# Transformer layer: ALiBi causal attention, then a mixture-of-experts feed-forward block

A Trainium2 kernel in raw Bass, and a series of changes to it. Each change is traced through the code, then its result is given.

The kernel runs three phases on five engine streams: normalisation with the QKV projection, attention over 8 steps of four heads each, and the output projection with the gated expert network. The first and third phases loop over 4 chunks of 512 tokens; attention is pipelined, so that the maxima of one step run beside the scores of the step before it. The sync engine moves activations between DRAM and SBUF, the tensor engine accumulates in the eight banks of `ps`, and the scalar, vector and gpsimd engines do the rest. Ordering between engines is by explicit semaphores, with most thresholds computed from the chunk or step number. Buffers such as `qk_out`, `v_out`, `att` and `y_c` are reused, and each reuse waits on the count of the DMAs that read them.

## The inputs

The reference program's inputs, by name, type and shape:

~~~text
L0_attn_hidden_states: float32 [2, 1024, 512]
L0_attn_w_qkv: float32 [512, 1536]
L0_attn_b_qkv: float32 [1536]
L0_attn_w_proj: float32 [512, 512]
L0_attn_b_proj: float32 [512]
L0_ffn_gate_w: float32 [8, 512]
L0_ffn_w1: float32 [8, 352, 512]
L0_ffn_w2: float32 [8, 512, 352]
L0_ffn_w3: float32 [8, 352, 512]
L0_ffn_sw1: float32 [352, 512]
L0_ffn_sw2: float32 [512, 352]
L0_ffn_sw3: float32 [352, 512]
L0_ffn_expert_bias: float32 [8]
~~~

## The kernel

This version passes the check below. Parts that the changes do not touch are left out, as marked.

~~~python
import math
from contextlib import ExitStack
import numpy as np
import concourse.bass as bass
from concourse import mybir
F32 = mybir.dt.float32
F32R = mybir.dt.float32r
BF16 = mybir.dt.bfloat16
U32 = mybir.dt.uint32
ALU = mybir.AluOpType
ACT = mybir.ActivationFunctionType
P = 128
B, S, D = 2, 1024, 512
HEADS, HD = 16, 32
GROUPS = HEADS // 4
STEPS = B * GROUPS
DC = D // P
CH = 512
HALVES = S // CH
CHUNKS = B * HALVES
TT = CH // P
QT = S // P
HID = 352
MT = 3
MROWS = [128, 128, HID - 256]
E = 8
EPS = 1e-5
MASKED = -1e30
QMID = 256
def slopes():
    start = 2.0 ** (-2.0 ** (-(math.log2(HEADS) - 3)))
    return np.array([start * start ** i for i in range(HEADS)], np.float32)
# ... lines 33 to 52 left out
    def __init__(self, sem, per_turn):
        self.sem, self.per_turn, self.n, self.base = sem, per_turn, 0, 0
    def turn(self, index):
        assert self.n in (0, self.per_turn), self.n
        self.base, self.n = index * self.per_turn, 0
    def post(self, ins):
        ins.then_inc(self.sem, 1)
        self.n += 1
    @property
    def count(self):
        return self.base + self.n
    def link(self, eng, ins):
        self.post(ins)
        eng.wait_ge(self.sem, self.count)
SCORE_UNITS = [(pair, qc, j) for pair in range(2) for qc in range(2) for j in range(4 * qc + 4)]
MAX_UNITS = [(h, i) for h in range(4) for i in range(QT)]
NS, NM = len(SCORE_UNITS), len(MAX_UNITS)
MAX_BY = 20
def max_units_at(v):
    return range(NM * v // MAX_BY, NM * (v + 1) // MAX_BY) if v < MAX_BY else range(0)
def group_of(v):
    pair, qc, _ = SCORE_UNITS[v]
    return 2 * pair + qc
GROUP_END = {v: group_of(v) for v in range(NS) if v == NS - 1 or group_of(v + 1) != group_of(v)}
C_UNITS = [("gate",), ("scores",), ("spread", 0)] + [("hidden", -1, m) for m in range(MT)]
for _e in range(E):
    C_UNITS += ([("spread", _e + 1)] if _e + 1 < E else []) + [("hidden", _e, m) for m in range(MT)]
C_SLOT = {u: n % 2 for n, u in enumerate(C_UNITS)}
C_TURN = {u: sum(1 for w in C_UNITS[:n] if C_SLOT[w] == n % 2) for n, u in enumerate(C_UNITS)}
C_TURNS = [sum(1 for u in C_UNITS if C_SLOT[u] == s) for s in range(2)]
A_CHAIN = 3
C_CHAIN = 18
def build(nc, x_in, wqkv, bqk, bv, wp, bp, gate, w1, w3, w2, sw1, sw3, sw2, eb,
          rel, pos, slp_in, ident_in, future_in, sel_in, iota_in, out):
    ctx = ExitStack()
    with ctx:
        def sem(name):
            return ctx.enter_context(nc.semaphore(name))
        def place(stack, name, shape, dt):
            return stack.enter_context(nc.sbuf_tensor(name, shape, dt))
        qk_d = nc.dram_tensor("qk_split", (STEPS, 2, 2, P, S), F32, kind="Internal").ap()
        v_d = nc.dram_tensor("v_rows", (STEPS, S, P), F32, kind="Internal").ap()
        att_d = nc.dram_tensor("attended", (STEPS, P, S), F32, kind="Internal").ap()
# ... lines 96 to 171 left out
        ps = ctx.enter_context(nc.psum_tensor("ps", [P, 8, 512], F32))
# ... lines 173 to 239 left out
        def wait_alone(eng, sem, value):
            eng.wait_ge(sem, value)
            eng.sem_inc(waited_alone, 1)
        @block.sync
        def _(sp):
            sp.dma_start(ident[:, :], ident_in).then_inc(consts_in, 16)
            wq = wqkv.rearrange("(d p) n -> p d n", p=P)
            def load_x(b, half):
                sp.dma_start(x_a[:, half, :, :],
                             x_in[b, half * CH:(half + 1) * CH, :].rearrange("(t p) n -> p t n", p=P)
                             ).then_inc(ax_in[half], 16)
# ... lines 251 to 253 left out
                             ).then_inc(wraw_in[third], 16)
            load_x(0, 1)
            sp.dma_start(bqk_a[:, :], bqk).then_inc(consts_in, 16)
            sp.dma_start(bv_a[:, :], bv).then_inc(consts_in, 16)
            sp.wait_ge(w_lo_done, 1)
            sp.dma_start(wraw[:, 0, :, :], wq[:, :, 2 * D:3 * D]).then_inc(wraw_in[0], 16)
            with sp.Fori(0, B) as b:
                for half in range(HALVES):
                    c = b * HALVES + half
                    wait_alone(sp, a_xn, c + 1)
                    load_x((b + 1) % B, half)
                    for g in range(12):
                        slot = g % 4
                        sp.wait_ge(a_ev, c * 12 + g + 1)
                        if g < 8:
                            sp.dma_start(
                                qk_d[b * GROUPS + g % 4, g // 4, :, :, half * CH:(half + 1) * CH]
                                .rearrange("l p n -> p l n"),
                                qk_out[:, slot, :, :].bitcast(F32)).then_inc(qk_stored[slot], 16)
                        else:
                            row = half * CH + slot * P
                            for hg in range(GROUPS):
                                sp.dma_start(v_d[b * GROUPS + hg, row:row + P, :],
                                             v_out[:, slot, hg * P:(hg + 1) * P]
                                             ).then_inc(v_stored[slot], 16)
            for half in range(HALVES):
                sp.wait_ge(ax_in[half], 16 * (B + 1))
            for s in range(4):
                sp.wait_ge(qk_stored[s], 16 * 2 * CHUNKS)
                sp.wait_ge(v_stored[s], 16 * GROUPS * CHUNKS)
            sp.dma_start(rel_b[:, :], rel).then_inc(b_tab, 16)
            sp.dma_start(pos_b[:, :], pos).then_inc(b_tab, 16)
            def load_pair(it, par, pair):
                if not (isinstance(it, int) and it < 2):
                    sp.wait_ge(b_pv, (it - 2) * NS + (pair + 1) * NS // 2)
                heads = slice(2 * pair, 2 * pair + 2)
                for t, dst, halves in ((0, q_st[par], (0, 1, 0)), (1, k_st[par], (0, 0, 1))):
                    for r, l in enumerate(halves):
                        sp.dma_start(dst[HD * r:HD * (r + 1), heads, :].bitcast(F32),
                                     qk_d[it, t, l, 64 * pair:64 * (pair + 1), :]
                                     .rearrange("(h d) n -> d h n", d=HD)).then_inc(b_in[par][pair], 16)
                for h in range(2 * pair, 2 * pair + 2):
                    sp.dma_start(v_st[par][:, :, h, 0:HD],
                                 v_d[it, :, h * HD:(h + 1) * HD].rearrange("(j p) d -> p j d", p=P)
                                 ).then_inc(b_in[par][pair], 16)
                if pair == 0:
                    sp.dma_start(slp[par][:, :], slp_in[it % GROUPS]).then_inc(b_in[par][0], 16)
            def store_rows(it, par):
                if isinstance(it, int) and it == 0:
                    sp.wait_ge(b_rows_init, 1)
                sp.wait_ge(b_shhi, it + 1)
                sp.dma_start(q_st[par][96:97, :, :].bitcast(F32).rearrange("p h (i n) -> p (h i) n", n=P),
                             shift_hi[:, :].bitcast(F32)).then_inc(b_rows, 16)
                sp.wait_ge(b_shlo, it + 1)
                sp.dma_start(q_st[par][97:98, :, :].bitcast(F32).rearrange("p h (i n) -> p (h i) n", n=P),
                             shift_lo[:, :].bitcast(F32)).then_inc(b_rows, 16)
            def store_att(it, par):
                sp.wait_ge(b_att, 4 * it + 4)
                sp.dma_start(att_d[it], att[par][:, :]).then_inc(att_stored[par], 16)
            def sp_step(it, par, more=True, maxima=True, scores=True):
                if more:
                    load_pair(it + 1, 1 - par, 0)
                if maxima:
                    store_rows(it, par)
                if scores:
                    store_att(it - 1, 1 - par)
                if more:
                    load_pair(it + 1, 1 - par, 1)
            sp.wait_ge(b_init, 1)
            load_pair(0, 0, 0)
            load_pair(0, 0, 1)
            sp_step(0, 0, scores=False)
            sp_step(1, 1)
            with sp.Fori(1, STEPS // 2 - 1) as n:
                sp_step(2 * n, 0)
                sp_step(2 * n + 1, 1)
            sp_step(STEPS - 2, 0)
            sp_step(STEPS - 1, 1, more=False)
            sp_step(STEPS, 0, more=False, maxima=False)
            for n in range(2):
                sp.wait_ge(att_stored[n], 16 * STEPS // 2)
            att_rows = att_d.rearrange("(b g) p n -> b p g n", b=B)
            def load_att(b, half):
                sp.dma_start(att_c[:, :, :], att_rows[b, :, :, half * CH:(half + 1) * CH]
                             ).then_inc(c_att, 16)
            def load_tokens(b, half):
                sp.dma_start(x_c[:, :, :],
                             x_in[b, half * CH:(half + 1) * CH, :].rearrange("(t p) n -> p t n", p=P)
                             ).then_inc(c_x, 16)
# ... lines 343 to 347 left out
            sp.dma_start(y_c[:, :, 0:HID], sw3.rearrange("(d p) n -> p d n", p=P)).then_inc(c_sraw[1], 16)
            sp.dma_start(g_c[:, :, :], sw2.rearrange("m p n -> p m n")).then_inc(c_sraw[2], 16)
            sp.dma_start(gate_c[:, :, :], gate).then_inc(c_w, 16)
            sp.dma_start(eb_c[:, :], eb).then_inc(c_w, 16)
            sp.dma_start(iota_c[:, :], iota_in).then_inc(c_w, 16)
            sp.dma_start(sel_c[:, :, :], sel_in).then_inc(c_w, 16)
            with sp.Fori(0, B) as b:
                for half in range(HALVES):
                    c = b * HALVES + half
                    after = (b, 1) if half == 0 else ((b + 1) % B, 0)
                    wait_alone(sp, c_proj, c + 1)
                    load_att(*after)
                    wait_alone(sp, c_out, c + 1)
                    sp.dma_start(out[b, half * CH:(half + 1) * CH, :].rearrange("(t p) n -> p t n", p=P),
                                 y_c[:, :, :]).then_inc(c_stored, 16)
                    load_tokens(*after)
            sp.wait_ge(c_stored, 16 * CHUNKS)
            sp.wait_ge(c_att, 16 * (CHUNKS + 1))
            sp.wait_ge(c_x, 16 * (CHUNKS + 1))
        @block.gpsimd
        def _(pool):
            pool.dma_start(future[:, :], future_in).then_inc(mask_in, 16)
            for e in range(E):
                pool.dma_start(w13r[:, e, 0, :, :], w1[e].rearrange("(d p) n -> p d n", p=P)
                               ).then_inc(routed_in, 16)
                pool.dma_start(w13r[:, e, 1, :, :], w3[e].rearrange("(d p) n -> p d n", p=P)
                               ).then_inc(routed_in, 16)
                pool.dma_start(w2r[:, e, :, :], w2[e].rearrange("m p n -> p m n")
                               ).then_inc(routed_in, 16)
            for s in range(4):
                pool.wait_ge(qk_stored[s], 16 * 2 * CHUNKS)
                pool.wait_ge(v_stored[s], 16 * GROUPS * CHUNKS)
            for n in range(2):
                last = pool.memset(v_st[n][:, :, :, :], 1.0)
            last.then_inc(b_init, 1)
            pool.wait_ge(b_tab, 32)
            def tables(it, par, n):
                pool.wait_ge(b_in[par][0], 9 * 16 * (n + 1))
                if not (isinstance(it, int) and it < 2):
                    wait_alone(pool, b_exp, 2 * NS * (it - 1))
                for h in range(4):
                    last = pool.tensor_scalar(key_bias[par][:, h, :], pos_b[:, 0:8],
                                              slp[par][:, h:h + 1], None, ALU.mult)
                last.then_inc(b_kbias, 1)
                for h in range(4):
                    if not (isinstance(it, int) and it == 0 and h < 2):
                        wait_alone(pool, b_max, (it * 4 + h - 1) * QT)
                    pool.tensor_scalar(alibi[:, h % 2, :], rel_b[:, :], slp[par][:, h:h + 1], None,
                                       ALU.mult).then_inc(b_alibi, 1)
            tables(0, 0, 0)
            pool.wait_ge(b_alibi, 4)
            for n in range(2):
                pool.memset(q_st[n][96:128, :, :].bitcast(F32), 0.0)
                last = pool.memset(k_st[n][96:128, :, :].bitcast(F32), 1.0)
            last.then_inc(b_rows_init, 1)
            pool.wait_ge(b_rows_init, 1)
            tables(1, 1, 0)
            with pool.Fori(1, STEPS // 2) as n:
                tables(2 * n, 0, n)
                tables(2 * n + 1, 1, n)
            pool.wait_ge(routed_in, 16 * 3 * E)
        @block.scalar
        def _(act):
            def split_w(third):
                act.wait_ge(wraw_in[third % 2], 16 * (third // 2 + 1))
                act.copy(wqkv_hi[:, :, third * D:(third + 1) * D], wraw[:, third % 2, :, :]
                         ).then_inc(w_hi_done, 1)
            act.wait_ge(consts_in, 48)
            act.copy(identb[:, :], ident[:, :]).then_inc(consts_b, 1)
            for third in range(3):
                split_w(third)
            with act.Fori(0, B) as b:
                for half in range(HALVES):
                    c = b * HALVES + half
                    act.wait_ge(a_var, c + 1)
                    act.activation(std_a[:, :], var_a[:, :], ACT.Sqrt).then_inc(a_std, 1)
                    for d in range(DC):
                        act.wait_ge(a_tr, c * DC + d + 1)
                        act.copy(xT_hi_a[:, d, :], ps[:, d, :]).then_inc(a_xhi, 1)
                    for g in range(8):
                        act.wait_ge(a_mm, c * 12 + g + 1)
                        if g >= 4:
                            act.wait_ge(qk_stored[g % 4], (c * 2 + 1) * 16)
                        act.activation(qk_out[:, g % 4, 0, :], ps[:, 4 + g % 4, :], ACT.Identity,
                                       bias=bqk_a[:, g:g + 1]).then_inc(a_hi, 1)
                    for slot in range(4):
                        act.wait_ge(qk_stored[slot], (c + 1) * 32)
            def exps(it, par, v):
                pair, qc, j = SCORE_UNITS[v]
                q0 = max(P * j, CH * qc)
                width = CH * (qc + 1) - q0
                if v == 0:
                    act.wait_ge(b_kbias, it + 1)
                for e in range(2):
                    act.wait_ge(b_st, (it * NS + v) * 2 + e + 1)
                    if e == 0 and not (v < 3 and isinstance(it, int) and it == 0):
                        act.wait_ge(b_pv, it * NS + (v - 2))
                    act.activation(probs[:, v % 3, e, 0:width], ps[:, 4 + e, 0:width], ACT.Exp,
                                   bias=key_bias[par][:, 2 * pair + e, j - 4 * qc + 4:j - 4 * qc + 5],
                                   scale=1.0 / HD).then_inc(b_exp, 1)
            def shift_rows(it):
                act.wait_ge(b_shT, it + 1)
                if not (isinstance(it, int) and it == 0):
                    act.wait_ge(b_rows, 32 * it)
                act.copy(shift_hi[:, :], ps[0:4 * QT, 0, 0:P]).then_inc(b_shhi, 1)
            def act_step(it, par, maxima=True, scores=True):
                for v in range(NS):
                    if scores:
                        exps(it - 1, 1 - par, v)
                    if v == MAX_BY + 1 and maxima:
                        shift_rows(it)
            act_step(0, 0, scores=False)
            act_step(1, 1)
            with act.Fori(1, STEPS // 2) as n:
                act_step(2 * n, 0)
                act_step(2 * n + 1, 1)
            act_step(STEPS, 0, maxima=False)
            act.wait_ge(c_sraw[0], 16)
            act.copy(s13_hi[:, 0, :, :], xT[:, :, 0:HID]).then_inc(c_shi, 1)
            act.wait_ge(c_sraw[1], 16)
            act.copy(s13_hi[:, 1, :, :], y_c[:, :, 0:HID]).then_inc(c_shi, 1)
            act.wait_ge(c_sraw[2], 16)
            act.copy(s2_hi[:, :, :], g_c[:, :, :]).then_inc(c_shi, 1)
            with act.Fori(0, B) as b:
                for half in range(HALVES):
                    c = b * HALVES + half
                    for k in range(2):
                        act.wait_ge(c_var, c * 3 + k + 1)
                        act.activation(std_c[:, :], var_c[:, :], ACT.Sqrt).then_inc(c_std, 1)
                    act.wait_ge(c_slo, 3)
# ... lines 478 to 481 left out
                    for n, u in enumerate(C_UNITS):
# ... lines 483 to 485 left out
                        if u[0] == "gate":
                            act.activation(sc_c[:, :, :],
                                           ps[:, bank, 0:TT * E].rearrange("p (t e) -> p t e", e=E),
                                           ACT.Sigmoid).then_inc(c_free[slot], 1)
                        elif u[0] == "scores":
                            act.copy(scT_c[:, :], ps[0:E, bank, :]).then_inc(c_free[slot], 1)
                        elif u[0] == "hidden":
                            _, e, m = u
# ... lines 494 to 501 left out
                        if u == ("hidden", 0, 0):
                            for m in range(MT):
                                w = ("hidden", -1, m)
                                act.wait_ge(c_free[C_SLOT[w]], c * C_TURNS[C_SLOT[w]] + C_TURN[w] + 1)
                                act.copy(g_hi[0:MROWS[m], m, :], g_c[0:MROWS[m], m, :]).then_inc(c_ghi, 1)
                    act.wait_ge(c_var, c * 3 + 3)
                    act.activation(std_c[:, :], var_c[:, :], ACT.Sqrt).then_inc(c_std, 1)
        @block.vector
        def _(dve):
# ... lines 511 to 513 left out
            def norm_a(c, b, half):
                ca.turn(c)
                dve.wait_ge(ax_in[half], 16 * (b + 1))
                for t in range(TT):
                    last = dve.bn_stats(st_a[:, t, :], x_a[:, half, t, :])
                ca.post(last)
                wait_alone(dve, a_chain, ca.count)
                for t in range(TT):
                    last = dve.bn_aggr(mv_a[:, t, :], st_a[:, t, :])
                ca.link(dve, last)
                dve.tensor_scalar(var_a[:, :], mv_a[:, :, 1], EPS, None, ALU.add).then_inc(a_var, 1)
                dve.wait_ge(a_std, c + 1)
                ca.link(dve, dve.reciprocal(rstd_a[:, :], std_a[:, :]))
                for t in range(TT):
                    last = dve.tensor_scalar(xn_a[:, t, :], x_a[:, half, t, :], mv_a[:, t, 0:1],
                                             rstd_a[:, t:t + 1], ALU.subtract, ALU.mult)
                last.then_inc(a_xn, 1)
            def split_w(third):
                dve.wait_ge(w_hi_done, third + 1)
                dve.tensor_tensor(wqkv_lo[:, :, third * D:(third + 1) * D], wraw[:, third % 2, :, :],
                                  wqkv_hi[:, :, third * D:(third + 1) * D], ALU.subtract
                                  ).then_inc(w_lo_done, 1)
            for third in range(3):
                split_w(third)
            with dve.Fori(0, B) as b:
                for half in range(HALVES):
                    c = b * HALVES + half
                    norm_a(c, b, half)
                    for d in range(DC):
                        dve.wait_ge(a_xhi, c * DC + d + 1)
                        dve.tensor_tensor(xT_lo_a[:, d, :], ps[:, d, :], xT_hi_a[:, d, :],
                                          ALU.subtract).then_inc(a_xlo, 1)
                    for g in range(12):
                        slot = g % 4
                        if g < 8:
                            dve.wait_ge(a_hi, c * 8 + g + 1)
                            dve.scalar_tensor_tensor(
                                out=qk_out[:, slot, 1, :], in0=ps[:, 4 + slot, :],
                                scalar=bqk_a[:, g:g + 1], in1=qk_out[:, slot, 0, :],
                                op0=ALU.add, op1=ALU.subtract).then_inc(a_ev, 1)
                        else:
                            dve.wait_ge(a_mm, c * 12 + g + 1)
                            if half:
                                dve.wait_ge(v_stored[slot], 16 * GROUPS * c)
                            dve.tensor_tensor(v_out[:, slot, :], ps[:, 4 + slot, :], bv_a[:, :],
                                              ALU.add).then_inc(a_ev, 1)
                for slot in range(4):
                    dve.wait_ge(v_stored[slot], 16 * GROUPS * HALVES * (b + 1))
            for s in range(4):
                dve.wait_ge(qk_stored[s], 16 * 2 * CHUNKS)
                dve.wait_ge(v_stored[s], 16 * GROUPS * CHUNKS)
            dve.wait_ge(b_tab, 32)
            def row_max(it, u):
                h, i = MAX_UNITS[u]
# ... lines 568 to 577 left out
                    biased[:, u % 2, 0:width],
                    ps[:, bank:bank + 2, :].rearrange("p a b -> p (a b)")[:, 0:width],
                    alibi[:, h % 2, S - width:S], 1.0, -3e38, ALU.add, ALU.max,
                    rowmax[:, h, i:i + 1]).then_inc(b_max, 1)
            def shifts(it, par):
                dve.wait_ge(b_max, it * NM + NM)
                if not (isinstance(it, int) and it == 0):
                    dve.wait_ge(b_shT, it)
                for h in range(4):
                    last = dve.scalar_tensor_tensor(
                        out=shift[:, h, :], in0=pos_b[:, 8:16], scalar=slp[par][:, h:h + 1],
                        in1=rowmax[:, h, :], op0=ALU.mult, op1=ALU.subtract)
                last.then_inc(b_shift, 1)
            def shift_low(it):
                dve.wait_ge(b_shhi, it + 1)
                dve.tensor_tensor(shift_lo[:, :], ps[0:4 * QT, 0, 0:P], shift_hi[:, :], ALU.subtract
                                  ).then_inc(b_shlo, 1)
            def normalise(it, par, v, n):
                g = GROUP_END[v]
                pair, qc = divmod(g, 2)
                bank = 6 + g % 2
                dve.wait_ge(b_pv, it * NS + v + 1)
                if g == 2 and not (isinstance(it, int) and it == 0):
                    dve.wait_ge(att_stored[1 - par], 16 * (n + par))
                if not (isinstance(it, int) and it == 0 and g < 2):
                    dve.wait_ge(b_att, it * 4 + g - 1)
                dve.reciprocal(rsum[:, g % 2, :], ps[:, bank, :]).then_inc(b_rec, 1)
                dve.wait_ge(b_rec, it * 4 + g + 1)
                for e in range(2):
                    h = 2 * pair + e
                    last = dve.tensor_tensor(att[par][HD * h:HD * (h + 1), qc * CH:(qc + 1) * CH],
                                             ps[64 * e:64 * e + HD, bank, :],
                                             rsum[64 * e + HD:64 * e + 2 * HD, g % 2, :], ALU.mult)
                last.then_inc(b_att, 1)
            def dve_step(it, par, n, maxima=True, scores=True):
                for v in range(NS):
                    if maxima:
                        for u in max_units_at(v):
                            row_max(it, u)
                        if v == MAX_BY:
                            shifts(it, par)
                        if v == MAX_BY + 1:
                            shift_low(it)
                    if scores and v - 2 in GROUP_END:
                        normalise(it - 1, 1 - par, v - 2, n)
                if scores:
                    normalise(it - 1, 1 - par, NS - 1, n)
            dve_step(0, 0, 0, scores=False)
            dve_step(1, 1, 0)
            with dve.Fori(1, STEPS // 2) as n:
                dve_step(2 * n, 0, n - 1)
                dve_step(2 * n + 1, 1, n)
            dve_step(STEPS, 0, STEPS // 2 - 1, maxima=False)
            for n in range(2):
                dve.wait_ge(att_stored[n], 16 * STEPS // 2)
            dve.wait_ge(c_shi, 1)
            dve.tensor_tensor(s13_lo[:, 0, :, :], xT[:, :, 0:HID], s13_hi[:, 0, :, :],
# ... lines 635 to 643 left out
            def stats(c, k, src):
                for t in range(TT):
                    last = dve.bn_stats(st_c[:, t, :], src(t))
                cc.post(last)
                wait_alone(dve, c_chain, cc.count)
                for t in range(TT):
                    last = dve.bn_aggr(mv_c[:, t, :], st_c[:, t, :])
                cc.link(dve, last)
                dve.tensor_scalar(var_c[:, :], mv_c[:, :, 1], EPS, None, ALU.add).then_inc(c_var, 1)
                dve.wait_ge(c_std, c * 3 + k + 1)
                cc.link(dve, dve.reciprocal(rstd_c[:, :], std_c[:, :]))
            def normed(t, dst, src):
                return dve.tensor_scalar(dst, src, mv_c[:, t, 0:1], rstd_c[:, t:t + 1],
                                         ALU.subtract, ALU.mult)
            with dve.Fori(0, B) as b:
                for half in range(HALVES):
                    c = b * HALVES + half
                    cc.turn(c)
                    dve.wait_ge(c_proj, c + 1)
                    for t in range(TT):
                        last = dve.tensor_tensor(y_c[:, t, :], ps[:, t, :], bp_c[:, :], ALU.add)
                    cc.link(dve, last)
                    stats(c, 0, lambda t: y_c[:, t, :])
                    for t in range(TT):
                        last = normed(t, y_c[:, t, :], y_c[:, t, :])
                    cc.link(dve, last)
# ... lines 670 to 681 left out
                    u = ("gate",)
                    dve.wait_ge(c_free[C_SLOT[u]], c * C_TURNS[C_SLOT[u]] + C_TURN[u] + 1)
                    for t in range(TT):
                        last = dve.tensor_tensor(scb_c[:, t, :], sc_c[:, t, :], eb_c[:, :], ALU.add)
                    cc.post(last)
                    wait_alone(dve, c_chain, cc.count)
                    for t in range(TT):
                        last = dve.max(top_c[:, t, :], scb_c[:, t, :])
# ... lines 690 to 706 left out
                    for n, u in enumerate(C_UNITS):
# ... lines 708 to 719 left out
                        elif u[0] == "hidden":
# ... lines 721 to 730 left out
                            dve.tensor_tensor(dst, silu[0:r, t % 2, :], ps[0:r, bank + 1, :],
                                              ALU.mult).then_inc(c_free[slot], 1)
                        if u == ("hidden", 0, 0):
                            for m in range(MT):
# ... lines 735 to 740 left out
                    for t in range(TT):
                        last = normed(t, y_c[:, t, :], ps[:, t, :])
                    last.then_inc(c_y, 1)
                    dve.wait_ge(c_y, c + 1)
                    for t in range(TT):
                        last = dve.tensor_tensor(y_c[:, t, :], y_c[:, t, :], x_c[:, t, :], ALU.add)
                    last.then_inc(c_out, 1)
                    dve.wait_ge(c_stored, 16 * (c + 1))
        @block.tensor
        def _(pe):
            def split_product(dst, terms, start=True, stop=True):
                for n, (lhsT, rhs) in enumerate(terms):
                    last = pe.matmul(dst, lhsT, rhs, start=start and n == 0,
                                     stop=stop and n == len(terms) - 1)
                return last
            pe.wait_ge(consts_in, 48)
            with pe.Fori(0, B) as b:
                for half in range(HALVES):
                    c = b * HALVES + half
                    pe.wait_ge(a_xn, c + 1)
                    for d in range(DC):
                        for t in range(TT):
                            last = pe.transpose(ps[:, d, t * P:(t + 1) * P],
                                                xn_a[:, t, d * P:(d + 1) * P], ident[:, :])
                        last.then_inc(a_tr, 1)
                    pe.wait_ge(a_xlo, (c + 1) * DC)
                    for g in range(12):
                        if g % 4 == 0 and half == 0:
                            pe.wait_ge(w_lo_done, g // 4 + 1)
                        if g >= 4:
                            pe.wait_ge(a_ev, c * 12 + g - 3)
                        terms = []
                        for d in range(DC):
                            if g < 8:
                                hi, lo = (w[:, d, g * P:(g + 1) * P] for w in (wqkv_hi, wqkv_lo))
                                terms += [(hi, xT_hi_a[:, d, :]), (hi, xT_lo_a[:, d, :]),
                                          (lo, xT_hi_a[:, d, :])]
                            else:
                                t = g - 8
                                hi, lo = (w[:, d, t * P:(t + 1) * P] for w in (xT_hi_a, xT_lo_a))
                                terms += [(hi, wqkv_hi[:, d, 2 * D:]), (hi, wqkv_lo[:, d, 2 * D:]),
                                          (lo, wqkv_hi[:, d, 2 * D:])]
                        split_product(ps[:, 4 + g % 4, :], terms).then_inc(a_mm, 1)
            pe.wait_ge(a_ev, 12 * CHUNKS)
            pe.wait_ge(consts_b, 1)
            pe.wait_ge(mask_in, 16)
            def max_scores(it, u, par):
                h, i = MAX_UNITS[u]
                width = P * (i + 1)
                if u == 0 and not (isinstance(it, int) and it == 0):
                    pe.wait_ge(b_shlo, it)
                if not (u < 2 and isinstance(it, int) and it == 0):
                    pe.wait_ge(b_max, it * NM + (u - 1))
                for c in range(0, width, 512):
                    w = min(512, width - c)
                    last = pe.matmul(ps[:, 2 * (u % 2) + c // 512, 0:w],
# ... lines 797 to 813 left out
            def values_of(it, v, par):
                pair, qc, j = SCORE_UNITS[v]
                g = group_of(v)
                q0 = max(P * j, CH * qc)
                width = CH * (qc + 1) - q0
                if j == 0 and not (g < 2 and isinstance(it, int) and it == 0):
                    pe.wait_ge(b_att, it * 4 + (g - 1))
                for e in range(2):
                    pe.wait_ge(b_exp, (it * NS + v) * 2 + e + 1)
                    last = pe.matmul(ps[64 * e:64 * (e + 1), 6 + g % 2, q0 - CH * qc:CH],
                                     v_st[par][:, j, 2 * pair + e, :],
                                     probs[:, v % 3, e, 0:width],
                                     start=j == 0, stop=j == 4 * qc + 3)
                last.then_inc(b_pv, 1)
            def pe_step(it, par, n, maxima=True, scores=True):
                if scores:
                    pe.wait_ge(b_rows, 32 * it)
                for v in range(NS):
                    if scores:
                        scores_of(it - 1, v, 1 - par)
                    if maxima:
                        for u in max_units_at(v):
                            if u == 0:
                                pe.wait_ge(b_in[par][0], 9 * 16 * (n + 1))
                            if u == NM // 2:
                                pe.wait_ge(b_in[par][1], 8 * 16 * (n + 1))
                            max_scores(it, u, par)
                    if scores and v:
                        values_of(it - 1, v - 1, 1 - par)
                    if maxima and v == MAX_BY + 1:
                        pe.wait_ge(b_shift, it + 1)
                        pe.transpose(ps[0:4 * QT, 0, 0:P],
                                     shift[:, :, :].rearrange("p h i -> p (h i)"), ident[:, :]
                                     ).then_inc(b_shT, 1)
                if scores:
                    values_of(it - 1, NS - 1, 1 - par)
            pe_step(0, 0, 0, scores=False)
            pe_step(1, 1, 0)
            with pe.Fori(1, STEPS // 2) as n:
                pe_step(2 * n, 0, n)
                pe_step(2 * n + 1, 1, n)
            pe_step(STEPS, 0, None, maxima=False)
            pe.wait_ge(b_att, 4 * STEPS)
            pe.wait_ge(c_w, 96)
            def down(c, e):
                if e < 0:
                    pe.wait_ge(c_glo, (c + 1) * MT)
                else:
                    u = ("hidden", e, MT - 1)
                    pe.wait_ge(c_free[C_SLOT[u]], c * C_TURNS[C_SLOT[u]] + C_TURN[u] + 1)
                    u = ("hidden", e, MT - 2)
                    pe.wait_ge(c_free[C_SLOT[u]], c * C_TURNS[C_SLOT[u]] + C_TURN[u] + 1)
                for t in range(TT):
                    tok = slice(t * P, (t + 1) * P)
                    for m in range(MT):
                        r = MROWS[m]
                        if e < 0:
                            last = split_product(
                                ps[:, t, :],
                                [(g_hi[0:r, m, tok], s2_hi[0:r, m, :]),
                                 (g_hi[0:r, m, tok], s2_lo[0:r, m, :]),
                                 (g_lo[0:r, m, tok], s2_hi[0:r, m, :])], start=m == 0, stop=False)
                        else:
                            last = pe.matmul(ps[:, t, :], gr[0:r, e % 2, m, tok], w2r[0:r, e, m, :],
                                             start=False, stop=e == E - 1 and m == MT - 1)
                last.then_inc(c_down, 1)
            with pe.Fori(0, B) as b:
                for half in range(HALVES):
                    c = b * HALVES + half
                    pe.wait_ge(c_att, 16 * (c + 1))
                    for t in range(TT):
                        for g in range(GROUPS):
                            last = pe.matmul(ps[:, t, :], att_c[:, g, t * P:(t + 1) * P],
                                             wp_c[:, g, :], start=g == 0, stop=g == GROUPS - 1)
                    last.then_inc(c_proj, 1)
                    pe.wait_ge(c_xn, c + 1)
                    for d in range(DC):
                        for t in range(TT):
                            last = pe.transpose(ps[:, d, t * P:(t + 1) * P],
                                                y_c[:, t, d * P:(d + 1) * P], ident[:, :])
                        last.then_inc(c_tr, 1)
                    for n, u in enumerate(C_UNITS):
                        slot = C_SLOT[u]
                        bank = 4 + 2 * slot
                        if C_TURN[u]:
                            pe.wait_ge(c_free[slot], c * C_TURNS[slot] + C_TURN[u])
                        if u[0] == "gate":
                            pe.wait_ge(c_xT, (c + 1) * DC)
                            for t in range(TT):
                                for d in range(DC):
                                    last = pe.matmul(ps[:, bank, t * E:(t + 1) * E],
                                                     xT[:, d, t * P:(t + 1) * P], gate_c[:, d, :],
# ... lines 906 to 911 left out
                        elif u[0] == "spread":
                            w = ("scores",)
                            pe.wait_ge(c_free[C_SLOT[w]], c * C_TURNS[C_SLOT[w]] + C_TURN[w] + 1)
                            last = pe.matmul(ps[:, bank, :], sel_c[:, u[1], :], scT_c[:, :],
                                             start=True, stop=True)
                        else:
# ... lines 918 to 922 left out
                            elif m == 0:
                                w = ("spread", e)
                                pe.wait_ge(c_free[C_SLOT[w]], c * C_TURNS[C_SLOT[w]] + C_TURN[w] + 1)
                                if e == 0:
                                    pe.wait_ge(routed_in, 16 * 3 * E)
# ... lines 928 to 936 left out
                                                   xs[:, e % 2, d, :])]
                                last = split_product(ps[0:r, bank + k, :], terms)
                        last.then_inc(c_use, 1)
                        if u[0] == "hidden" and u[1] >= 0 and u[2] == MT - 1:
                            down(c, u[1] - 1)
                    down(c, E - 1)
                    pe.wait_ge(c_y, c + 1)
C_UNITS_HIDDEN = [u for u in C_UNITS if u[0] == "hidden"]
def kernel(**inputs):
    import concourse.bacc as _bacc
    from concourse.bass_utils import run_bass_kernel_spmd as _run
    get = {k: np.asarray(v) for k, v in inputs.items()}
    pad = MT * P - HID
    def columns(w):
        return np.ascontiguousarray(np.swapaxes(w, -1, -2))
    def rows_padded(w):
        w = columns(w)
        w = np.pad(w, [(0, 0)] * (w.ndim - 2) + [(0, pad), (0, 0)])
        return w.reshape(*w.shape[:-2], MT, P, D)
    b_qkv = get["L0_attn_b_qkv"]
    arrays = {
        "x": get["L0_attn_hidden_states"],
        "wqkv": get["L0_attn_w_qkv"],
        "bqk": columns(b_qkv[:2 * D].reshape(8, P)),
        "bv": np.broadcast_to(b_qkv[2 * D:], (P, D)),
        "wp": get["L0_attn_w_proj"],
        "bp": np.broadcast_to(get["L0_attn_b_proj"], (P, D)),
        "gate": columns(get["L0_ffn_gate_w"]).reshape(DC, P, E).transpose(1, 0, 2),
        "w1": columns(get["L0_ffn_w1"]),
        "w3": columns(get["L0_ffn_w3"]),
        "w2": rows_padded(get["L0_ffn_w2"]),
        "sw1": columns(get["L0_ffn_sw1"]),
        "sw3": columns(get["L0_ffn_sw3"]),
        "sw2": rows_padded(get["L0_ffn_sw2"]),
        "eb": np.broadcast_to(get["L0_ffn_expert_bias"], (P, E)),
        **constants(),
    }
    arrays = {k: np.ascontiguousarray(v) for k, v in arrays.items()}
    nc = _bacc.Bacc("TRN2", target_bir_lowering=False, num_devices=1)
    args = [nc.dram_tensor(f"in_{k}", v.shape, mybir.dt.from_np(v.dtype), kind="ExternalInput").ap()
            for k, v in arrays.items()]
    args.append(nc.dram_tensor("y", (B, S, D), F32, kind="ExternalOutput").ap())
    build(nc, *args)
    arrays = {f"in_{k}": v for k, v in arrays.items()}
    return _run(nc, [arrays], core_ids=[0]).results[0]["y"]
~~~

## The check

Each version is built for the chip and then run in the instruction-level simulator with its race detector on. The run must end, and the outputs must be finite and agree with the reference within bounds. A version can fail by a data race (a PSUM bank conflict among them), a semaphore race, a deadlock, NaN or inf, wrong values, a read of memory that it has not written, or a refusal by the build. The simulator fills memory that was never written with NaN and refuses most reads of bytes that still belong to an earlier tile.

## Change 1, to the kernel above

~~~diff
--- before.py
+++ after.py
@@ -257,7 +257,7 @@
             sp.dma_start(bv_a[:, :], bv).then_inc(consts_in, 16)
             sp.wait_ge(w_lo_done, 1)
             sp.dma_start(wraw[:, 0, :, :], wq[:, :, 2 * D:3 * D]).then_inc(wraw_in[0], 16)
-            with sp.Fori(0, B) as b:
+            for b in range(0, B):
                 for half in range(HALVES):
                     c = b * HALVES + half
                     wait_alone(sp, a_xn, c + 1)
@@ -324,7 +324,7 @@
             load_pair(0, 0, 1)
             sp_step(0, 0, scores=False)
             sp_step(1, 1)
-            with sp.Fori(1, STEPS // 2 - 1) as n:
+            for n in range(1, STEPS // 2 - 1):
                 sp_step(2 * n, 0)
                 sp_step(2 * n + 1, 1)
             sp_step(STEPS - 2, 0)
@@ -351,7 +351,7 @@
             sp.dma_start(eb_c[:, :], eb).then_inc(c_w, 16)
             sp.dma_start(iota_c[:, :], iota_in).then_inc(c_w, 16)
             sp.dma_start(sel_c[:, :, :], sel_in).then_inc(c_w, 16)
-            with sp.Fori(0, B) as b:
+            for b in range(0, B):
                 for half in range(HALVES):
                     c = b * HALVES + half
                     after = (b, 1) if half == 0 else ((b + 1) % B, 0)
@@ -402,7 +402,7 @@
             last.then_inc(b_rows_init, 1)
             pool.wait_ge(b_rows_init, 1)
             tables(1, 1, 0)
-            with pool.Fori(1, STEPS // 2) as n:
+            for n in range(1, STEPS // 2):
                 tables(2 * n, 0, n)
                 tables(2 * n + 1, 1, n)
             pool.wait_ge(routed_in, 16 * 3 * E)
@@ -416,7 +416,7 @@
             act.copy(identb[:, :], ident[:, :]).then_inc(consts_b, 1)
             for third in range(3):
                 split_w(third)
-            with act.Fori(0, B) as b:
+            for b in range(0, B):
                 for half in range(HALVES):
                     c = b * HALVES + half
                     act.wait_ge(a_var, c + 1)
@@ -458,7 +458,7 @@
                         shift_rows(it)
             act_step(0, 0, scores=False)
             act_step(1, 1)
-            with act.Fori(1, STEPS // 2) as n:
+            for n in range(1, STEPS // 2):
                 act_step(2 * n, 0)
                 act_step(2 * n + 1, 1)
             act_step(STEPS, 0, maxima=False)
@@ -468,7 +468,7 @@
             act.copy(s13_hi[:, 1, :, :], y_c[:, :, 0:HID]).then_inc(c_shi, 1)
             act.wait_ge(c_sraw[2], 16)
             act.copy(s2_hi[:, :, :], g_c[:, :, :]).then_inc(c_shi, 1)
-            with act.Fori(0, B) as b:
+            for b in range(0, B):
                 for half in range(HALVES):
                     c = b * HALVES + half
                     for k in range(2):
@@ -535,7 +535,7 @@
                                   ).then_inc(w_lo_done, 1)
             for third in range(3):
                 split_w(third)
-            with dve.Fori(0, B) as b:
+            for b in range(0, B):
                 for half in range(HALVES):
                     c = b * HALVES + half
                     norm_a(c, b, half)
@@ -624,7 +624,7 @@
                     normalise(it - 1, 1 - par, NS - 1, n)
             dve_step(0, 0, 0, scores=False)
             dve_step(1, 1, 0)
-            with dve.Fori(1, STEPS // 2) as n:
+            for n in range(1, STEPS // 2):
                 dve_step(2 * n, 0, n - 1)
                 dve_step(2 * n + 1, 1, n)
             dve_step(STEPS, 0, STEPS // 2 - 1, maxima=False)
@@ -655,7 +655,7 @@
             def normed(t, dst, src):
                 return dve.tensor_scalar(dst, src, mv_c[:, t, 0:1], rstd_c[:, t:t + 1],
                                          ALU.subtract, ALU.mult)
-            with dve.Fori(0, B) as b:
+            for b in range(0, B):
                 for half in range(HALVES):
                     c = b * HALVES + half
                     cc.turn(c)
@@ -745,7 +745,7 @@
                     for t in range(TT):
                         last = dve.tensor_tensor(y_c[:, t, :], y_c[:, t, :], x_c[:, t, :], ALU.add)
                     last.then_inc(c_out, 1)
-                    dve.wait_ge(c_stored, 16 * (c + 1))
+            cc.turn(0)
         @block.tensor
         def _(pe):
             def split_product(dst, terms, start=True, stop=True):
@@ -758,6 +758,7 @@
                 for half in range(HALVES):
                     c = b * HALVES + half
                     pe.wait_ge(a_xn, c + 1)
+                    pe.wait_ge(a_xlo, c * DC)
                     for d in range(DC):
                         for t in range(TT):
                             last = pe.transpose(ps[:, d, t * P:(t + 1) * P],
@@ -849,7 +850,7 @@
                     values_of(it - 1, NS - 1, 1 - par)
             pe_step(0, 0, 0, scores=False)
             pe_step(1, 1, 0)
-            with pe.Fori(1, STEPS // 2) as n:
+            for n in range(1, STEPS // 2):
                 pe_step(2 * n, 0, n)
                 pe_step(2 * n + 1, 1, n)
             pe_step(STEPS, 0, None, maxima=False)
@@ -877,7 +878,7 @@
                             last = pe.matmul(ps[:, t, :], gr[0:r, e % 2, m, tok], w2r[0:r, e, m, :],
                                              start=False, stop=e == E - 1 and m == MT - 1)
                 last.then_inc(c_down, 1)
-            with pe.Fori(0, B) as b:
+            for b in range(0, B):
                 for half in range(HALVES):
                     c = b * HALVES + half
                     pe.wait_ge(c_att, 16 * (c + 1))
~~~

The change unrolls every `Fori` loop except the tensor engine's first into Python loops, adds an `a_xlo` wait before that loop's transposes, drops the vector engine's per-chunk `c_stored` wait, and ends with `cc.turn(0)`. Two things are to be checked: whether the `isinstance(it, int)` guards still emit every wait needed with integer steps, and whether each store of `y_c` finishes before the next chunk rewrites `y_c`.

The guards test `isinstance(it, int) and it == 0`, some with a further condition, or `it < 2` in `load_pair` and `tables`. In the unrolled loops `n` starts at 1, so `it` is at least 2. `exps`, `values_of` and `normalise` receive `it - 1`, at least 1, and `load_pair` receives `it + 1`. For these integers no guard drops a wait that a register value would emit, so this place holds.

The vector engine ends chunk 0 by posting `c_out`. The sync engine waits for it and then starts a 1 MiB store from `y_c`, which adds 16 to `c_stored`. By the Trainium skill's page "DMA: Bandwidth & Descriptors", only the full 16 says that all of it is done.

The vector engine's next wait is `dve.wait_ge(c_proj, c + 1)`, for 2. The tensor engine's second `c_proj` post needs `c_att` at 32, from a load issued before the store, and `c_y` at 1, posted before `c_out`. `cc.turn(0)` only checks and sets Python fields. The sole remaining `c_stored` wait is the sync engine's, after its loop. Chunk 1 therefore overwrites `y_c` with nothing ordering it behind the store's read.

Verdict: it fails with a data race.

Result: the version failed with a data race.

~~~text
RaceCondition: Single-core race (core 0)
WRITE(y_c) without proper synchronization with prior op READ(y_c) that updates c_stored to 16, but this WRITE only waited on c_stored >= 0. The prior op is SDMA packets on HWDGE queue of SP (qSPDynamicHW) engines 0,1,2,3,4,5,6,7,8,9,10,11,12,13,14,15 (#282 on engine 0).
Prior Instruction I-445 :  SP DMACopy out=[dt.float32@y_set:[[512, 128], [65536, 4], [1, 512]]] in=[dt.float32@y_c_set:[[2048, 128], [512, 4], [1, 512]]] queue=qSPDynamicHW mode=Copy oob_is_err=True cce_op=AluOpType.bypass single_packet=False ant_dge_precooked=True  update:S[c_stored]+=16
Current Instruction I-4065 : DVE TensorTensor wait:S[c_proj]>=2 out=[dt.float32@y_c_set:[[2048, 128], [1, 512]]] in=[dt.float32@ps_set:[[4096, 128], [1, 512]], dt.float32@bp_c_set:[[512, 128], [1, 512]]] op=AluOpType.add 
~~~

## Change 2, to the kernel above

~~~diff
--- before.py
+++ after.py
@@ -524,6 +524,7 @@
                 dve.tensor_scalar(var_a[:, :], mv_a[:, :, 1], EPS, None, ALU.add).then_inc(a_var, 1)
                 dve.wait_ge(a_std, c + 1)
                 ca.link(dve, dve.reciprocal(rstd_a[:, :], std_a[:, :]))
+                dve.wait_ge(a_tr, c * DC)
                 for t in range(TT):
                     last = dve.tensor_scalar(xn_a[:, t, :], x_a[:, half, t, :], mv_a[:, t, 0:1],
                                              rstd_a[:, t:t + 1], ALU.subtract, ALU.mult)
@@ -553,12 +554,9 @@
                                 op0=ALU.add, op1=ALU.subtract).then_inc(a_ev, 1)
                         else:
                             dve.wait_ge(a_mm, c * 12 + g + 1)
-                            if half:
-                                dve.wait_ge(v_stored[slot], 16 * GROUPS * c)
+                            dve.wait_ge(v_stored[slot], 16 * GROUPS * c)
                             dve.tensor_tensor(v_out[:, slot, :], ps[:, 4 + slot, :], bv_a[:, :],
                                               ALU.add).then_inc(a_ev, 1)
-                for slot in range(4):
-                    dve.wait_ge(v_stored[slot], 16 * GROUPS * HALVES * (b + 1))
             for s in range(4):
                 dve.wait_ge(qk_stored[s], 16 * 2 * CHUNKS)
                 dve.wait_ge(v_stored[s], 16 * GROUPS * CHUNKS)
~~~

The change adds an `a_tr` wait before `norm_a` writes `xn_a`, makes the `v_stored` wait before each `v_out` write unconditional, and removes the `v_stored` waits closing each batch. Two things are to be checked: whether all four stores from a `v_out` slot finish before that slot is rewritten in either half, and whether `a_tr` at `c * DC` means the previous chunk's transposes have read `xn_a`.

In each chunk the sync engine issues `GROUPS` = 4 stores from each `v_out` slot, each adding 16 to `v_stored[slot]`, so a chunk adds 64. It issues them after `sp.wait_ge(a_ev, c * 12 + g + 1)`, hence after chunk `c` has written the slot. Before that write the count can be at most 64·c, and `16 * GROUPS * c` asks for exactly that: 0, 64, 128 and 192 for chunks 0 to 3. The wait stands in both halves, so all earlier stores from a slot have finished whenever it is rewritten. The stores of the last chunk are covered by the wait for 256 after the loop.

The tensor engine posts `a_tr` once per `d`, on the last of four transposes, so `DC` = 4 times a chunk. The Trainium skill's page "TensorE: Matmul & The Clock Gate" states that matmuls, of which a transpose is one, complete in program order. Chunk `c`'s transposes wait for `a_xn` at `c + 1`, posted only after `xn_a` is written. A count of `c * DC` therefore means that every earlier chunk's transposes have read `xn_a`, and none is missing.

Verdict: it passes the check.

Result: the version passed the check.

## Change 3, to the kernel above

~~~diff
--- before.py
+++ after.py
@@ -597,8 +597,8 @@
                 pair, qc = divmod(g, 2)
                 bank = 6 + g % 2
                 dve.wait_ge(b_pv, it * NS + v + 1)
-                if g == 2 and not (isinstance(it, int) and it == 0):
-                    dve.wait_ge(att_stored[1 - par], 16 * (n + par))
+                if g == 0:
+                    dve.wait_ge(att_stored[par], 16 * n)
                 if not (isinstance(it, int) and it == 0 and g < 2):
                     dve.wait_ge(b_att, it * 4 + g - 1)
                 dve.reciprocal(rsum[:, g % 2, :], ps[:, bank, :]).then_inc(b_rec, 1)
@@ -660,6 +660,7 @@
                     c = b * HALVES + half
                     cc.turn(c)
                     dve.wait_ge(c_proj, c + 1)
+                    dve.wait_ge(c_stored, 16 * c)
                     for t in range(TT):
                         last = dve.tensor_tensor(y_c[:, t, :], ps[:, t, :], bp_c[:, :], ALU.add)
                     cc.link(dve, last)
~~~

The change moves the `att_stored` wait in `normalise` from group 2 to group 0, now on the step's own parity for `16 * n`, and adds a `c_stored` wait before each chunk's first `y_c` write. Two things are to be checked: whether `16 * n` covers the last store from `att[par]` at every call, and whether the `c_stored` count of `16 * c` is always reached without blocking the chunk.

`normalise` handles attention step k = `it - 1` of the caller. Its calls pass k = 0 with `n` = 0, k = 2n - 1 with `n - 1`, k = 2n with `n`, and k = 7 with 3, so its `n` is always k // 2, and its `par` is k's parity. `att[par]` was stored once for each earlier step of that parity, k // 2 times, 16 each. Step k's own store waits for `b_att` at 4k + 4, so `16 * n` covers every earlier store. Group 0 is the first to write, and groups 1 to 3 follow it on the same queue.

The wait can be met: `b_pv` has shown that the tensor engine passed `pe.wait_ge(b_rows, 32 * it)` of step k + 1. The sync engine had then issued the rows of step k, which come after `store_att` of step k - 2 in its program.

Each chunk makes one `y_c` store, worth 16 on `c_stored`. The previous chunk still closes with `dve.wait_ge(c_stored, 16 * (c + 1))`, which for chunk `c - 1` is `16 * c`. Chunk 0 asks for 0. The added wait is already met.

Verdict: it passes the check.

Result: the version passed the check.

## Change 4, to the kernel above

~~~diff
--- before.py
+++ after.py
@@ -257,7 +257,7 @@
             sp.dma_start(bv_a[:, :], bv).then_inc(consts_in, 16)
             sp.wait_ge(w_lo_done, 1)
             sp.dma_start(wraw[:, 0, :, :], wq[:, :, 2 * D:3 * D]).then_inc(wraw_in[0], 16)
-            with sp.Fori(0, B) as b:
+            for b in range(0, B):
                 for half in range(HALVES):
                     c = b * HALVES + half
                     wait_alone(sp, a_xn, c + 1)
@@ -324,7 +324,7 @@
             load_pair(0, 0, 1)
             sp_step(0, 0, scores=False)
             sp_step(1, 1)
-            with sp.Fori(1, STEPS // 2 - 1) as n:
+            for n in range(1, STEPS // 2 - 1):
                 sp_step(2 * n, 0)
                 sp_step(2 * n + 1, 1)
             sp_step(STEPS - 2, 0)
@@ -351,7 +351,7 @@
             sp.dma_start(eb_c[:, :], eb).then_inc(c_w, 16)
             sp.dma_start(iota_c[:, :], iota_in).then_inc(c_w, 16)
             sp.dma_start(sel_c[:, :, :], sel_in).then_inc(c_w, 16)
-            with sp.Fori(0, B) as b:
+            for b in range(0, B):
                 for half in range(HALVES):
                     c = b * HALVES + half
                     after = (b, 1) if half == 0 else ((b + 1) % B, 0)
@@ -402,7 +402,7 @@
             last.then_inc(b_rows_init, 1)
             pool.wait_ge(b_rows_init, 1)
             tables(1, 1, 0)
-            with pool.Fori(1, STEPS // 2) as n:
+            for n in range(1, STEPS // 2):
                 tables(2 * n, 0, n)
                 tables(2 * n + 1, 1, n)
             pool.wait_ge(routed_in, 16 * 3 * E)
@@ -416,7 +416,7 @@
             act.copy(identb[:, :], ident[:, :]).then_inc(consts_b, 1)
             for third in range(3):
                 split_w(third)
-            with act.Fori(0, B) as b:
+            for b in range(0, B):
                 for half in range(HALVES):
                     c = b * HALVES + half
                     act.wait_ge(a_var, c + 1)
@@ -458,7 +458,7 @@
                         shift_rows(it)
             act_step(0, 0, scores=False)
             act_step(1, 1)
-            with act.Fori(1, STEPS // 2) as n:
+            for n in range(1, STEPS // 2):
                 act_step(2 * n, 0)
                 act_step(2 * n + 1, 1)
             act_step(STEPS, 0, maxima=False)
@@ -468,7 +468,7 @@
             act.copy(s13_hi[:, 1, :, :], y_c[:, :, 0:HID]).then_inc(c_shi, 1)
             act.wait_ge(c_sraw[2], 16)
             act.copy(s2_hi[:, :, :], g_c[:, :, :]).then_inc(c_shi, 1)
-            with act.Fori(0, B) as b:
+            for b in range(0, B):
                 for half in range(HALVES):
                     c = b * HALVES + half
                     for k in range(2):
@@ -535,7 +535,7 @@
                                   ).then_inc(w_lo_done, 1)
             for third in range(3):
                 split_w(third)
-            with dve.Fori(0, B) as b:
+            for b in range(0, B):
                 for half in range(HALVES):
                     c = b * HALVES + half
                     norm_a(c, b, half)
@@ -624,7 +624,7 @@
                     normalise(it - 1, 1 - par, NS - 1, n)
             dve_step(0, 0, 0, scores=False)
             dve_step(1, 1, 0)
-            with dve.Fori(1, STEPS // 2) as n:
+            for n in range(1, STEPS // 2):
                 dve_step(2 * n, 0, n - 1)
                 dve_step(2 * n + 1, 1, n)
             dve_step(STEPS, 0, STEPS // 2 - 1, maxima=False)
@@ -655,7 +655,7 @@
             def normed(t, dst, src):
                 return dve.tensor_scalar(dst, src, mv_c[:, t, 0:1], rstd_c[:, t:t + 1],
                                          ALU.subtract, ALU.mult)
-            with dve.Fori(0, B) as b:
+            for b in range(0, B):
                 for half in range(HALVES):
                     c = b * HALVES + half
                     cc.turn(c)
@@ -754,7 +754,7 @@
                                      stop=stop and n == len(terms) - 1)
                 return last
             pe.wait_ge(consts_in, 48)
-            with pe.Fori(0, B) as b:
+            for b in range(0, B):
                 for half in range(HALVES):
                     c = b * HALVES + half
                     pe.wait_ge(a_xn, c + 1)
@@ -849,7 +849,7 @@
                     values_of(it - 1, NS - 1, 1 - par)
             pe_step(0, 0, 0, scores=False)
             pe_step(1, 1, 0)
-            with pe.Fori(1, STEPS // 2) as n:
+            for n in range(1, STEPS // 2):
                 pe_step(2 * n, 0, n)
                 pe_step(2 * n + 1, 1, n)
             pe_step(STEPS, 0, None, maxima=False)
@@ -877,7 +877,7 @@
                             last = pe.matmul(ps[:, t, :], gr[0:r, e % 2, m, tok], w2r[0:r, e, m, :],
                                              start=False, stop=e == E - 1 and m == MT - 1)
                 last.then_inc(c_down, 1)
-            with pe.Fori(0, B) as b:
+            for b in range(0, B):
                 for half in range(HALVES):
                     c = b * HALVES + half
                     pe.wait_ge(c_att, 16 * (c + 1))
~~~

The change replaces every `Fori` loop on all five engines with a Python `range` loop over the same bounds, leaving the loop bodies as they were. Two things are to be checked: whether `ca.turn` and `cc.turn` give `a_chain` and `c_chain` thresholds that match the increments across the unrolled chunks, and whether the `isinstance(it, int)` guards still emit every wait needed when `it` is an integer.

`turn` sets `base` to `index * self.per_turn` and `n` to 0, and `post` adds one to both the semaphore and `n`. `norm_a` posts three times a chunk, for the last `bn_stats`, the last `bn_aggr` and the `reciprocal`, and `A_CHAIN` is 3. With `c` from 0 to 3 the bases are 0, 3, 6 and 9, so the thresholds run from 1 to 12, each equal to the posts made so far. For `cc` the bases are 0, 18, 36 and 54. A trip with `b` in a register yields the same numbers, because `index` is the same `c` and `n` restarts at every `turn`.

The ranges keep the bounds: 0 and 1 for `b`, 1 and 2 for the sync engine's attention loop, and 1 to 3 for the others. Loop steps have `it` of at least 2. `exps`, `values_of` and `normalise` get `it - 1`, at least 1, and `load_pair` gets `it + 1`, at least 3. The conditions `it == 0` and `it < 2` are false for all of these, so every wait behind a `not` guard is emitted, as it is for a register value. The `b_rows_init` wait in `store_rows`, meant for step 0 alone, is left out of the loop steps in both forms.

Verdict: it passes the check.

Result: the version passed the check.

## Change 5, on top of change 2

~~~diff
--- before.py
+++ after.py
@@ -423,15 +423,14 @@
                     act.activation(std_a[:, :], var_a[:, :], ACT.Sqrt).then_inc(a_std, 1)
                     for d in range(DC):
                         act.wait_ge(a_tr, c * DC + d + 1)
+                        if d == 0:
+                            act.wait_ge(a_mm, c * 12)
                         act.copy(xT_hi_a[:, d, :], ps[:, d, :]).then_inc(a_xhi, 1)
                     for g in range(8):
                         act.wait_ge(a_mm, c * 12 + g + 1)
-                        if g >= 4:
-                            act.wait_ge(qk_stored[g % 4], (c * 2 + 1) * 16)
+                        act.wait_ge(qk_stored[g % 4], (c * 2 + g // 4) * 16)
                         act.activation(qk_out[:, g % 4, 0, :], ps[:, 4 + g % 4, :], ACT.Identity,
                                        bias=bqk_a[:, g:g + 1]).then_inc(a_hi, 1)
-                    for slot in range(4):
-                        act.wait_ge(qk_stored[slot], (c + 1) * 32)
             def exps(it, par, v):
                 pair, qc, j = SCORE_UNITS[v]
                 q0 = max(P * j, CH * qc)
@@ -447,8 +446,7 @@
                                    scale=1.0 / HD).then_inc(b_exp, 1)
             def shift_rows(it):
                 act.wait_ge(b_shT, it + 1)
-                if not (isinstance(it, int) and it == 0):
-                    act.wait_ge(b_rows, 32 * it)
+                act.wait_ge(b_rows, 32 * it)
                 act.copy(shift_hi[:, :], ps[0:4 * QT, 0, 0:P]).then_inc(b_shhi, 1)
             def act_step(it, par, maxima=True, scores=True):
                 for v in range(NS):
@@ -579,8 +577,7 @@
                     rowmax[:, h, i:i + 1]).then_inc(b_max, 1)
             def shifts(it, par):
                 dve.wait_ge(b_max, it * NM + NM)
-                if not (isinstance(it, int) and it == 0):
-                    dve.wait_ge(b_shT, it)
+                dve.wait_ge(b_shT, it)
                 for h in range(4):
                     last = dve.scalar_tensor_tensor(
                         out=shift[:, h, :], in0=pos_b[:, 8:16], scalar=slp[par][:, h:h + 1],
@@ -595,8 +592,8 @@
                 pair, qc = divmod(g, 2)
                 bank = 6 + g % 2
                 dve.wait_ge(b_pv, it * NS + v + 1)
-                if g == 2 and not (isinstance(it, int) and it == 0):
-                    dve.wait_ge(att_stored[1 - par], 16 * (n + par))
+                if g == 0:
+                    dve.wait_ge(att_stored[par], 16 * n)
                 if not (isinstance(it, int) and it == 0 and g < 2):
                     dve.wait_ge(b_att, it * 4 + g - 1)
                 dve.reciprocal(rsum[:, g % 2, :], ps[:, bank, :]).then_inc(b_rec, 1)
@@ -658,6 +655,7 @@
                     c = b * HALVES + half
                     cc.turn(c)
                     dve.wait_ge(c_proj, c + 1)
+                    dve.wait_ge(c_stored, 16 * c)
                     for t in range(TT):
                         last = dve.tensor_tensor(y_c[:, t, :], ps[:, t, :], bp_c[:, :], ALU.add)
                     cc.link(dve, last)
@@ -743,7 +741,7 @@
                     for t in range(TT):
                         last = dve.tensor_tensor(y_c[:, t, :], y_c[:, t, :], x_c[:, t, :], ALU.add)
                     last.then_inc(c_out, 1)
-                    dve.wait_ge(c_stored, 16 * (c + 1))
+            cc.turn(0)
         @block.tensor
         def _(pe):
             def split_product(dst, terms, start=True, stop=True):
@@ -756,6 +754,7 @@
                 for half in range(HALVES):
                     c = b * HALVES + half
                     pe.wait_ge(a_xn, c + 1)
+                    pe.wait_ge(a_xlo, c * DC)
                     for d in range(DC):
                         for t in range(TT):
                             last = pe.transpose(ps[:, d, t * P:(t + 1) * P],
@@ -767,6 +766,8 @@
                             pe.wait_ge(w_lo_done, g // 4 + 1)
                         if g >= 4:
                             pe.wait_ge(a_ev, c * 12 + g - 3)
+                        else:
+                            pe.wait_ge(a_ev, c * 12)
                         terms = []
                         for d in range(DC):
                             if g < 8:
@@ -893,8 +894,7 @@
                     for n, u in enumerate(C_UNITS):
                         slot = C_SLOT[u]
                         bank = 4 + 2 * slot
-                        if C_TURN[u]:
-                            pe.wait_ge(c_free[slot], c * C_TURNS[slot] + C_TURN[u])
+                        pe.wait_ge(c_free[slot], c * C_TURNS[slot] + C_TURN[u])
                         if u[0] == "gate":
                             pe.wait_ge(c_xT, (c + 1) * DC)
                             for t in range(TT):
@@ -938,7 +938,6 @@
                         if u[0] == "hidden" and u[1] >= 0 and u[2] == MT - 1:
                             down(c, u[1] - 1)
                     down(c, E - 1)
-                    pe.wait_ge(c_y, c + 1)
 C_UNITS_HIDDEN = [u for u in C_UNITS if u[0] == "hidden"]
 def kernel(**inputs):
     import concourse.bacc as _bacc
~~~

The change makes several guarded waits unconditional, moves the `qk_stored`, `att_stored` and `c_stored` waits to buffer reuse, adds `a_mm`, `a_xlo` and `a_ev` waits, and removes the tensor engine's closing `c_y` wait. Two things are to be checked: whether the vector engine finishes reading `ps` banks 0–3 before the next chunk's projection writes them, and whether each `qk_out` slot is stored before it is rewritten.

`down` accumulates into `ps[:, t, :]` for t from 0 to 3, which are banks 0–3. The vector engine reads these sums to normalise them: the chunk's third `stats` call, among the lines left out, must take their statistics with `bn_stats` for the third square root on the scalar engine, and `normed(t, y_c[:, t, :], ps[:, t, :])` then reads them again and posts `c_y`. The tensor engine no longer waits for `c_y`. After `down(c, E - 1)` its next wait is `pe.wait_ge(c_att, 16 * (c + 1))` of the following chunk, and that load waits only for `c_proj` to reach the current chunk's count, a post that precedes every `down` of the chunk. In that chunk `c_xn` and `c_free` are waited for only after the projection. So the projection's matmuls can write bank 0 before the vector engine has finished reading it. The Trainium skill's page "PSUM — Partial Sum Buffer" says that hardware does not arbitrate such a pair; it is an error.

Each chunk stores a `qk_out` slot twice, 16 each. Before unit `g` of chunk `c` the earlier stores number `c * 2 + g // 4`, which at 16 each is exactly the new threshold, and the vector engine's half follows `a_hi`. That place holds, but the banks stay unordered between chunks.

Verdict: it fails with a data race.

Result: the version failed with a data race.

~~~text
PsumBankConflict: PSUM bank conflict (core 0): DVE READ(ps) and the earlier PE WRITE(ps) both use PSUM bank 0, partitions 0-31, and nothing orders them: the earlier instruction is PE instruction #2516 and engine DVE is only synchronized with PE instructions through #2512. Two engines may not access one 2048-byte PSUM bank within the same 32-partition quadrant at the same time, reads included and whether or not their bytes overlap (here partitions 0-127 on PE and 0-127 on DVE): the bank is one single-ported RAM per partition and the hardware does not arbitrate. On trn2 the NEFF runs to completion and NRT reports TRAINIUM_NC_ERROR_TYPE_PSUM_COLLISION (NRT_EXEC_COMPLETED_WITH_ERR, code 1004), a colliding read can return corrupted data and a colliding Activation or DVE write is mostly dropped; measured for every pairing of a PE write, an Activation read or write and a DVE read or write in one block, clean across quadrants and across banks. Order the two with a semaphore wait, or put them on different banks. (neuron-cc's scheduler fences such pairs, in a pass concourse does not run; Tile serializes the accesses to each PSUM bank.)
[cut]
~~~
